# A change to a kernel

A Trainium2 kernel in raw Bass. Each change is traced through the code before it is run; then its result is given, and at the end why.

## The inputs

From the reference program:

~~~python
kernel_name = 'mk_adj_resnorm_d1_adj_r2_ec7791'
_drawn_inputs = setup_inputs
def setup_inputs(seed: int=0):
    np.random.seed(seed)
    _w = jnp.asarray
    def _rec_inputs():
        import jax
        import jax.numpy as jnp
        _gk = jax.random.key(seed)
        x = -9.806e-05 + 1 * jax.random.normal(jax.random.fold_in(_gk, 1), (4096, 64), jnp.float32)
        _a = jax.random.bernoulli(jax.random.fold_in(_gk, 2), 0.000488281, (4096, 4096))
        adj = _a.astype(jnp.int32)
        return (x, adj)
    x, adj = _rec_inputs()
    def _L0_gnn_setup():
        import jax, jax.numpy as jnp
        import numpy as np
        ALPHA = 0.2
        NEG_BIG = -9000000000000000.0
        key = jax.random.key(seed)
        k1, k2, k3, k4, k5 = jax.random.split(key, 5)
        N, M, F_in, F_out = (4096, 4096, 64, 64)
        item_embs = jax.random.normal(k1, (N, F_in), dtype=jnp.float32)
        entity_embs = jax.random.normal(k2, (M, F_in), dtype=jnp.float32)
        adj = jax.random.randint(k3, (N, M), 0, 2, dtype=jnp.int32)
        W = jax.random.normal(k4, (F_in, F_out), dtype=jnp.float32)
        a = jax.random.normal(k5, (2 * F_out, 1), dtype=jnp.float32)
        return {'item_embs': item_embs, 'entity_embs': entity_embs, 'adj': adj, 'W': W, 'a': a}
    _L0_gnn_all = _L0_gnn_setup()
    _L0_gnn_in = {k: v for k, v in _L0_gnn_all.items() if k in ('entity_embs', 'W', 'a')}
    del _L0_gnn_all
    return {'x': x, 'adj': adj, 'L0_gnn_entity_embs': _L0_gnn_in['entity_embs'], 'L0_gnn_W': _L0_gnn_in['W'], 'L0_gnn_a': _L0_gnn_in['a']}
def setup_inputs(seed=0):
    import zlib
    import numpy as np
    out = dict(_drawn_inputs(seed))
    spreads = {}
    factors = {}
    for name, (base, spread) in spreads.items():
        noise = np.random.default_rng([zlib.crc32(name.encode()), seed]).standard_normal(out[name].shape)
        drawn = base * np.exp(spread * noise) if base else spread * noise
        out[name] = jnp.asarray(drawn.astype(out[name].dtype))
    for name, factor in factors.items():
        out[name] = (out[name] * factor).astype(out[name].dtype)
    return out
~~~

## The kernel

This version passes the check below.

~~~python
from contextlib import ExitStack
import concourse.bass as bass
from concourse import mybir
ALU = mybir.AluOpType
ACT = mybir.ActivationFunctionType
BF16 = mybir.dt.bfloat16
F32 = mybir.dt.float32
I32 = mybir.dt.int32
U16 = mybir.dt.uint16
AX_X = mybir.AxisListType.X
RMAX = bass.bass_isa.ReduceOp.max
P = 128
ALPHA = 0.2
EPS = 1e-5
WALL = 2.0 ** 90
LEVELS = 65000.0
WIDTHS = (512, 1024, 1024, 1024, 512)
def gat_layernorm(nc: bass.Bass, adj_t, x_t, x_rows, ent_t, ent_rows, w_t, a_cols, out):
    F, NJ = ent_t.shape
    NI = x_t.shape[1]
    WIDTH = WIDTHS
    BLOCKS, IB = len(WIDTH), max(WIDTH)
    START = [sum(WIDTH[:b]) for b in range(BLOCKS)]
    TILES = NJ // P
    PAIRS = TILES // 2
    CH = IB // P
    C_ALL = NI // P
    FE = F + 2
    BANK = 512
    BC = 4
    LAG = 3
    RING = PAIRS + LAG + 3
    AHEAD = 2
    PEEL = LAG + 7
    PR = 4
    with ExitStack() as ctx:
        def sb(name, shape, dt):
            return ctx.enter_context(nc.sbuf_tensor(name, shape, dt))
        def sem(name):
            return ctx.enter_context(nc.semaphore(name))
        aux = ctx.enter_context(nc.psum_tensor("aux", [P, 4 * BANK], F32))
        numer = [ctx.enter_context(nc.psum_tensor(f"numer{i}", [P, IB], F32)) for i in range(2)]
        adj_in = sb("adj_in", [P, 2, 2 * IB], I32)
        walls = sb("walls", [P, RING * 2 * IB], BF16)
        level = sb("level", [P, 2, IB], U16)
        top = sb("top", [P, 2, IB], U16)
        topf = sb("topf", [P, IB], F32)
        diag_a = topf[:, :].rearrange("p (c j) -> p c j", j=P)
        diag_b = sb("diag_b", [P, CH, P], F32)
        row_a = sb("row_a", [P, 2, IB], F32)
        row_b = sb("row_b", [P, 2, IB], F32)
        z = sb("z", [P, 4, IB], F32)
        masked = sb("masked", [P, 2, IB], F32)
        prob = sb("prob", [P, PR, IB], F32)
        ZR = 4
        ent = sb("ent", [P, TILES * FE], F32)
        ent3 = ent[:, :].rearrange("p (t f) -> p t f", f=FE)
        xr = sb("xr", [P, C_ALL, F], F32)
        numer_sb = sb("numer_sb", [P, IB], F32)
        ident = sb("ident", [P, P], F32)
        ones = sb("ones", [P, P], F32)
        wt = sb("wt", [F, F], F32)
        ac = sb("ac", [F, 2], F32)
        wa = sb("wa", [F, 2], F32)
        s2 = sb("s2", [P, TILES], F32)
        s2_08 = sb("s2_08", [P, TILES], F32)
        s2_02 = sb("s2_02", [P, TILES], F32)
        s2_lev = sb("s2_lev", [P, TILES], F32)
        s1 = sb("s1", [P, C_ALL], F32)
        ext = sb("ext", [P, 2], F32)
        gext = sb("gext", [P, 2], F32)
        sc = sb("sc", [P, 4], F32)
        q = sb("q", [P, CH], F32)
        mu = sb("mu", [P, CH], F32)
        sm = sb("sm", [P, CH], F32)
        mx = sb("mx", [P, CH], F32)
        col_a = sb("col_a", [P, CH], F32)
        col_b = sb("col_b", [P, CH], F32)
        bare = sb("bare", [P, C_ALL], F32)
        ent_sum = sb("ent_sum", [P, FE], F32)
        uniform = sb("uniform", [P, CH, FE], F32)
        rden = sb("rden", [P, CH], F32)
        h = sb("h", [P, CH, F], F32)
        neg = sb("neg", [P, CH, F], F32)
        eneg = neg
        y = sb("y", [P, CH, F], F32)
        sq = neg
        mean = sb("mean", [P, CH], F32)
        var = sb("var", [P, CH], F32)
        rstd = sb("rstd", [P, CH], F32)
        wall_col = sb("wall_col", [P, 1], F32)
        half = sb("half", [P, CH], F32)
        yout = neg
        tview = walls[:, (RING - 8) * 2 * IB:RING * 2 * IB].bitcast(F32)
        entT = tview[0:F, 0:NJ]
        xT = tview[0:F, NJ:NJ + NI]
        adj_loaded = [sem(f"adj_loaded{i}") for i in range(2)]
        w_loaded = sem("w_loaded")
        entT_loaded = sem("entT_loaded")
        xT_loaded = sem("xT_loaded")
        ent_loaded = sem("ent_loaded")
        x_loaded = sem("x_loaded")
        out_stored = sem("out_stored")
        ones_made = sem("ones_made")
        ident_zero = sem("ident_zero")
        ident_made = sem("ident_made")
        pad_made = sem("pad_made")
        wall_made = sem("wall_made")
        half_made = sem("half_made")
        wa_mm = sem("wa_mm")
        wa_made = sem("wa_made")
        s2_mm = sem("s2_mm")
        s1_mm = sem("s1_mm")
        sum_mm = sem("sum_mm")
        setup = sem("setup")
        ext_made = sem("ext_made")
        gext_made = sem("gext_made")
        sum_made = sem("sum_made")
        walls_made = sem("walls_made")
        level_made = sem("level_made")
        top_made = sem("top_made")
        z_made = sem("z_made")
        masked_made = sem("masked_made")
        prob_made = sem("prob_made")
        prob_used = sem("prob_used")
        topf_made = sem("topf_made")
        topT_made = sem("topT_made")
        col = sem("col")
        diag_made = sem("diag_made")
        rows_mm = sem("rows_mm")
        rows_made = sem("rows_made")
        numer_copied = sem("numer_copied")
        numerT_made = sem("numerT_made")
        uniform_made = sem("uniform_made")
        fin = sem("fin")
        eneg_made = sem("eneg_made")
        sq_made = sem("sq_made")
        rstd_made = sem("rstd_made")
        COLS = 7
        FINS = 13
        NEG_AT, Y_AT, VAR_AT = 5, 10, 12
        def slot(b, v, t=0, n=2):
            s = ((PAIRS * b + v) % RING) * (2 * IB)
            return walls[:, bass.ds(s + t * WIDTH[b], n * WIDTH[b])]
        def steps(eng, do):
            for k in range(BLOCKS + 2):
                for u in range(PEEL):
                    do(k, u)
                if k <= BLOCKS:
                    with eng.Fori(PEEL // 2, PAIRS // 2) as w:
                        do(k, w * 2)
                        do(k, w * 2 + 1, 1)
        def second(k, u, lag=LAG):
            early = isinstance(u, int) and u < lag
            b, v = (k - 2, u + PAIRS - lag) if early else (k - 1, u - lag)
            return (b, v) if 0 <= b < BLOCKS else None
        block = ctx.enter_context(nc.Block())
        @block.sync
        def _(sp):
            sp.dma_start(wt[:, :], w_t).then_inc(w_loaded, 16)
            sp.dma_start(ac[:, :], a_cols).then_inc(w_loaded, 16)
            sp.dma_start(entT, ent_t).then_inc(entT_loaded, 16)
            def load(k, u, odd):
                if not (k == 0 and isinstance(u, int) and u < 2):
                    sp.wait_ge(walls_made, PAIRS * k + u - 1)
                w = WIDTH[k]
                src = adj_t[NJ * START[k]:NJ * (START[k] + w)].rearrange("(v p m) -> v p m", p=P, m=2 * w)
                src = src[bass.ds(u, 1)].rearrange("v p m -> (v p) m")
                sp.dma_start(adj_in[:, odd, 0:2 * w], src).then_inc(adj_loaded[odd], 16)
            load(0, 0, 0)
            sp.dma_start(xT, x_t).then_inc(xT_loaded, 16)
            load(0, 1, 1)
            sp.dma_start(ent3[:, :, 0:F], ent_rows).then_inc(ent_loaded, 16)
            sp.dma_start(xr[:, :, :], x_rows).then_inc(x_loaded, 16)
            for k in range(BLOCKS + 2):
                if k < BLOCKS:
                    with sp.Fori(1 if k == 0 else 0, 3 * PAIRS // 8) as w:
                        load(k, w * 2, 0)
                        load(k, w * 2 + 1, 1)
                if k >= 2:
                    b = k - 2
                    sp.wait_ge(fin, FINS * (b + 1))
                    here = slice(START[b] // P, (START[b] + WIDTH[b]) // P)
                    sp.dma_start(out[:, here, :], yout[:, 0:WIDTH[b] // P, :]).then_inc(out_stored, 16)
                if k < BLOCKS:
                    with sp.Fori(3 * PAIRS // 8, PAIRS // 2) as w:
                        load(k, w * 2, 0)
                        load(k, w * 2 + 1, 1)
            sp.wait_ge(out_stored, 16 * BLOCKS)
        @block.scalar
        def _(act):
            def step(k, u, odd=None):
                odd = u % 2 if odd is None and isinstance(u, int) else (odd or 0)
                g = PAIRS * k + u
                if k < BLOCKS:
                    act.wait_ge(adj_loaded[odd], 16 * (PAIRS // 2 * k + 1) + 8 * (u - odd))
                    if k >= 2 or (k == 1 and not (isinstance(u, int) and u < RING - PAIRS)):
                        act.wait_ge(masked_made, 2 * (g - RING + 1))
                    nc.scalar.activation(slot(k, u), adj_in[:, odd, 0:2 * WIDTH[k]], ACT.Relu,
                                         bias=wall_col[:, :], scale=-WALL).then_inc(walls_made, 1)
                if second(k, u, LAG + AHEAD):
                    b, v = second(k, u, LAG + AHEAD)
                    place = 2 * ((odd + LAG + AHEAD) % 2)
                    for t in range(2):
                        n = TILES * b + 2 * v + t
                        act.wait_ge(masked_made, n + 1)
                        if not (b == 0 and isinstance(v, int) and v < PR // 2):
                            act.wait_ge(prob_used, n + 1 - PR)
                        nc.scalar.activation(prob[:, place + t, 0:WIDTH[b]], masked[:, t, 0:WIDTH[b]], ACT.Exp,
                                             bias=s2_02[:, bass.ds(2 * v + t, 1)]).then_inc(prob_made, 1)
                if 1 <= k <= BLOCKS and isinstance(u, int) and u == AHEAD + 1:
                    w = WIDTH[k - 1]
                    act.wait_ge(rows_mm, k)
                    nc.scalar.copy(row_a[:, (k - 1) % 2, 0:w], aux[:, 0:w]).then_inc(rows_made, 1)
                    nc.scalar.copy(row_b[:, (k - 1) % 2, 0:w], aux[:, IB:IB + w]).then_inc(rows_made, 1)
                if k >= 2 and isinstance(u, int):
                    b = k - 2
                    w, ch = WIDTH[b], WIDTH[b] // P
                    if u == LAG + AHEAD:
                        act.wait_ge(prob_used, TILES * (b + 1))
                        if b >= 1:
                            act.wait_ge(numerT_made, b)
                        nc.scalar.copy(numer_sb[0:FE, 0:w], numer[b % 2][0:FE, 0:w]).then_inc(numer_copied, 1)
                    if u == LAG + AHEAD + 2:
                        act.wait_ge(fin, FINS * b + NEG_AT)
                        nc.scalar.activation(eneg[:, 0:ch, :], neg[:, 0:ch, :], ACT.Exp).then_inc(eneg_made, 1)
                    if u == LAG + AHEAD + 3:
                        act.wait_ge(fin, FINS * b + Y_AT)
                        nc.scalar.activation(sq[:, 0:ch, :], y[:, 0:ch, :], ACT.Square).then_inc(sq_made, 1)
                if k == 0 and isinstance(u, int) and u == PEEL - 1:
                    act.wait_ge(s1_mm, 1)
            act.wait_ge(wall_made, 1)
            steps(act, step)
        @block.gpsimd
        def _(pool):
            nc.gpsimd.memset(ident[:, :], 0.0).then_inc(ident_zero, 1)
            pool.wait_ge(ident_zero, 1)
            nc.gpsimd.affine_select(out=ident[:, :], in_=ident[:, :], compare_op=ALU.not_equal, fill=1.0, base=0,
                                    pattern=[[-1, P]], channel_multiplier=1).then_inc(ident_made, 1)
            nc.gpsimd.memset(ent3[:, :, F:FE], 1.0).then_inc(pad_made, 1)
            nc.gpsimd.memset(half[:, :], -0.5).then_inc(half_made, 1)
            pool.wait_ge(ext_made, 2)
            nc.gpsimd.partition_all_reduce(gext[:, :], ext[:, :], P, RMAX).then_inc(gext_made, 1)
            def step(k, u, odd=None):
                odd = u % 2 if odd is None and isinstance(u, int) else (odd or 0)
                if k >= 2 and isinstance(u, int) and u == LAG:
                    b = k - 2
                    pool.wait_ge(sum_made, 1)
                    pool.wait_ge(col, COLS * (b + 1))
                    ch, c0 = WIDTH[b] // P, START[b] // P
                    nc.gpsimd.tensor_tensor(uniform[:, 0:ch, :],
                                            bare[:, c0:c0 + ch].unsqueeze(2).to_broadcast([P, ch, FE]),
                                            ent_sum[:, :].unsqueeze(1).to_broadcast([P, ch, FE]),
                                            ALU.mult).then_inc(uniform_made, 1)
                if second(k, u):
                    b, v = second(k, u)
                    for t in range(2):
                        n = TILES * b + 2 * v + t
                        pool.wait_ge(z_made, n + 1)
                        if not (b == 0 and isinstance(v, int) and v == 0):
                            pool.wait_ge(prob_made, n - 1)
                        nc.gpsimd.tensor_tensor(masked[:, t, 0:WIDTH[b]], z[:, 2 * ((odd + LAG) % 2) + t, 0:WIDTH[b]],
                                                slot(b, v, t, 1),
                                                ALU.subtract).then_inc(masked_made, 1)
                if k >= 2 and isinstance(u, int) and u == LAG + 4:
                    b = k - 2
                    pool.wait_ge(fin, FINS * b + VAR_AT)
                    ch = WIDTH[b] // P
                    nc.gpsimd.tensor_tensor(rstd[:, 0:ch], var[:, 0:ch], half[:, 0:ch], ALU.pow).then_inc(rstd_made, 1)
            steps(pool, step)
        @block.vector
        def _(dve):
            n_setup = [0]
            def link(ins):
                n_setup[0] += 1
                ins.then_inc(setup, 1)
                dve.wait_ge(setup, n_setup[0])
            nc.vector.memset(wall_col[:, :], WALL).then_inc(wall_made, 1)
            nc.vector.memset(ones[:, :], 1.0).then_inc(ones_made, 1)
            dve.wait_ge(wa_mm, 1)
            nc.vector.tensor_copy(wa[:, :], aux[0:F, BANK:BANK + 2]).then_inc(wa_made, 1)
            dve.wait_ge(s2_mm, 1)
            link(nc.vector.tensor_copy(s2[:, :], aux[:, 0:TILES]))
            nc.vector.tensor_reduce(ext[:, 0:1], s2[:, :], AX_X, ALU.max).then_inc(ext_made, 1)
            link(nc.vector.tensor_scalar(s2_lev[:, :], s2[:, :], -1.0, None, ALU.mult))
            nc.vector.tensor_reduce(ext[:, 1:2], s2_lev[:, :], AX_X, ALU.max).then_inc(ext_made, 1)
            nc.vector.tensor_scalar(s2_08[:, :], s2[:, :], 1.0 - ALPHA, None, ALU.mult)
            link(nc.vector.tensor_scalar(s2_02[:, :], s2[:, :], ALPHA, None, ALU.mult))
            dve.wait_ge(gext_made, 1)
            link(nc.vector.tensor_tensor(sc[:, 0:1], gext[:, 0:1], gext[:, 1:2], ALU.add))
            link(nc.vector.tensor_scalar(sc[:, 1:2], sc[:, 0:1], 1e-6, 1.0 / LEVELS, ALU.max, ALU.mult))
            link(nc.vector.reciprocal(sc[:, 2:3], sc[:, 1:2]))
            link(nc.vector.tensor_scalar(s2_lev[:, :], s2[:, :], gext[:, 1:2], sc[:, 2:3], ALU.add, ALU.mult))
            link(nc.vector.tensor_scalar(s2_lev[:, :], s2_lev[:, :], 1.0, None, ALU.add))
            def top_ends(b):
                dve.wait_ge(top_made, (PAIRS - 1) * (b + 1))
                if b >= 1:
                    dve.wait_ge(rows_mm, b)
                w = WIDTH[b]
                nc.vector.tensor_tensor(topf[:, 0:w], top[:, 0, 0:w], top[:, 1, 0:w], ALU.max).then_inc(topf_made, 1)
            def columns(b):
                n = [COLS * b]
                def chain(ins):
                    n[0] += 1
                    ins.then_inc(col, 1)
                    dve.wait_ge(col, n[0])
                ch, c0 = WIDTH[b] // P, START[b] // P
                here = slice(c0, c0 + ch)
                dve.wait_ge(topT_made, b + 1)
                chain(nc.vector.tensor_reduce(q[:, 0:ch], aux[:, 0:WIDTH[b]].rearrange("p (c j) -> p c j", j=P), AX_X, ALU.max))
                chain(nc.vector.tensor_scalar(bare[:, here], q[:, 0:ch], 0.0, None, ALU.is_equal))
                chain(nc.vector.tensor_scalar(mu[:, 0:ch], q[:, 0:ch], sc[:, 1:2], gext[:, 1:2], ALU.mult, ALU.subtract))
                chain(nc.vector.tensor_tensor(sm[:, 0:ch], mu[:, 0:ch], s1[:, here], ALU.add))
                chain(nc.vector.scalar_tensor_tensor(out=mx[:, 0:ch], in0=sm[:, 0:ch], scalar=ALPHA, in1=sm[:, 0:ch],
                                                     op0=ALU.mult, op1=ALU.max))
                chain(nc.vector.tensor_tensor(col_a[:, 0:ch], s1[:, here], mx[:, 0:ch], ALU.subtract))
                chain(nc.vector.scalar_tensor_tensor(out=col_b[:, 0:ch], in0=s1[:, here], scalar=ALPHA, in1=mx[:, 0:ch],
                                                     op0=ALU.mult, op1=ALU.subtract))
                if b == 0:
                    dve.wait_ge(ident_made, 1)
                for d, c in ((diag_a, col_a), (diag_b, col_b)):
                    nc.vector.tensor_tensor(d[:, 0:ch, :], ident[:, :].unsqueeze(1).to_broadcast([P, ch, P]),
                                            c[:, 0:ch].unsqueeze(2).to_broadcast([P, ch, P]),
                                            ALU.mult).then_inc(diag_made, 1)
            def finish(b, part):
                n = [FINS * b + {0: 0, 1: NEG_AT, 2: Y_AT, 3: VAR_AT}[part]]
                def chain(ins, hold=True):
                    n[0] += 1
                    ins.then_inc(fin, 1)
                    if hold:
                        dve.wait_ge(fin, n[0])
                ch, c0 = WIDTH[b] // P, START[b] // P
                wide = [P, ch, F]
                xs = xr[:, c0:c0 + ch, :]
                if part == 0:
                    dve.wait_ge(numerT_made, b + 1)
                    dve.wait_ge(uniform_made, b + 1)
                    banks, per = ch // BC, BC * FE
                    tr = aux[:, 0:banks * BANK].rearrange("p (a r) -> p a r", r=BANK)[:, :, 0:per]
                    uni = uniform[:, 0:ch, :].rearrange("p (a c) f -> p a (c f)", a=banks)
                    chain(nc.vector.tensor_tensor(uni, tr, uni, ALU.add))
                    chain(nc.vector.reciprocal(rden[:, 0:ch].unsqueeze(2), uniform[:, 0:ch, F:F + 1]))
                    chain(nc.vector.tensor_tensor(h[:, 0:ch, :], uniform[:, 0:ch, 0:F], rden[:, 0:ch].unsqueeze(2).to_broadcast(wide),
                                                  ALU.mult))
                    if b == 0:
                        dve.wait_ge(x_loaded, 16)
                    chain(nc.vector.tensor_tensor(h[:, 0:ch, :], h[:, 0:ch, :], xs, ALU.add))
                    if b >= 1:
                        dve.wait_ge(out_stored, 16 * b)
                    chain(nc.vector.tensor_scalar(neg[:, 0:ch, :], h[:, 0:ch, :], 0.0, None, ALU.min), hold=False)
                if part == 1:
                    dve.wait_ge(eneg_made, b + 1)
                    chain(nc.vector.scalar_tensor_tensor(out=h[:, 0:ch, :], in0=h[:, 0:ch, :], scalar=0.0, in1=eneg[:, 0:ch, :],
                                                         op0=ALU.max, op1=ALU.add))
                    chain(nc.vector.scalar_tensor_tensor(out=h[:, 0:ch, :], in0=h[:, 0:ch, :], scalar=-1.0, in1=xs,
                                                         op0=ALU.add, op1=ALU.add))
                    chain(nc.vector.tensor_reduce(mean[:, 0:ch], h[:, 0:ch, :], AX_X, ALU.add))
                    chain(nc.vector.tensor_scalar(mean[:, 0:ch], mean[:, 0:ch], 1.0 / F, None, ALU.mult))
                    chain(nc.vector.tensor_tensor(y[:, 0:ch, :], h[:, 0:ch, :], mean[:, 0:ch].unsqueeze(2).to_broadcast(wide),
                                                  ALU.subtract), hold=False)
                if part == 2:
                    dve.wait_ge(sq_made, b + 1)
                    chain(nc.vector.tensor_reduce(var[:, 0:ch], sq[:, 0:ch, :], AX_X, ALU.add))
                    chain(nc.vector.tensor_scalar(var[:, 0:ch], var[:, 0:ch], 1.0 / F, EPS, ALU.mult, ALU.add), hold=False)
                if part == 3:
                    dve.wait_ge(rstd_made, b + 1)
                    chain(nc.vector.tensor_tensor(yout[:, 0:ch, :], y[:, 0:ch, :],
                                                  rstd[:, 0:ch].unsqueeze(2).to_broadcast(wide), ALU.mult), hold=False)
            def step(k, u, odd=None):
                g = PAIRS * k + u
                fixed = isinstance(u, int)
                odd = u % 2 if odd is None and fixed else (odd or 0)
                if 1 <= k <= BLOCKS and fixed and u == 0:
                    top_ends(k - 1)
                if k < BLOCKS:
                    dve.wait_ge(walls_made, g + 1)
                    first = fixed and u == 0
                    dst = top if first else level
                    if first and k >= 1:
                        dve.wait_ge(topf_made, k)
                    if not first and not (k == 0 and fixed and u == 1):
                        dve.wait_ge(top_made, (PAIRS - 1) * k + u - 1)
                    for t in range(2):
                        nc.vector.tensor_scalar(dst[:, t, 0:WIDTH[k]], slot(k, u, t, 1), 0.0, s2_lev[:, bass.ds(2 * u + t, 1)],
                                                ALU.is_equal, ALU.mult).then_inc(level_made, 1)
                sec = second(k, u)
                for t in range(2):
                    if sec:
                        b, v = sec
                        n = TILES * b + 2 * v + t
                        if fixed and v == 0 and t == 0:
                            dve.wait_ge(rows_made, 2 * (b + 1))
                        if not (b == 0 and fixed and v < ZR // 2):
                            dve.wait_ge(masked_made, n + 1 - ZR)
                        nc.vector.scalar_tensor_tensor(out=z[:, 2 * ((odd + LAG) % 2) + t, 0:WIDTH[b]],
                                                       in0=row_a[:, b % 2, 0:WIDTH[b]],
                                                       scalar=s2_08[:, bass.ds(2 * v + t, 1)], in1=row_b[:, b % 2, 0:WIDTH[b]],
                                                       op0=ALU.add, op1=ALU.max).then_inc(z_made, 1)
                    if t == 0 and k < BLOCKS and not first:
                        dve.wait_ge(level_made, 2 * (g + 1))
                        now = top[:, :, 0:WIDTH[k]]
                        nc.vector.tensor_tensor(now, now, level[:, :, 0:WIDTH[k]],
                                                ALU.max).then_inc(top_made, 1)
                if 1 <= k <= BLOCKS and fixed and u == 1:
                    columns(k - 1)
                if k >= 2 and fixed and LAG + 1 <= u <= LAG + 4:
                    finish(k - 2, u - LAG - 1)
                if k == 0 and fixed and u == PEEL - 1:
                    dve.wait_ge(s1_mm, 1)
                    link(nc.vector.tensor_copy(s1[:, :], aux[:, 3 * BANK:3 * BANK + C_ALL]))
                    dve.wait_ge(sum_mm, 1)
                    nc.vector.tensor_copy(ent_sum[:, :], aux[:, 2 * BANK:2 * BANK + FE]).then_inc(sum_made, 1)
            steps(dve, step)
        @block.tensor
        def _(pe):
            pe.wait_ge(w_loaded, 32)
            nc.tensor.matmul(aux[0:F, BANK:BANK + 2], wt[:, :], ac[:, :], start=True, stop=True).then_inc(wa_mm, 1)
            pe.wait_ge(wa_made, 1)
            pe.wait_ge(entT_loaded, 16)
            for t in range(TILES):
                mm = nc.tensor.matmul(aux[:, t:t + 1], entT[:, t * P:(t + 1) * P], wa[:, 1:2], start=True, stop=True)
            mm.then_inc(s2_mm, 1)
            pe.wait_ge(xT_loaded, 16)
            for t in range(C_ALL):
                mm = nc.tensor.matmul(aux[:, 3 * BANK + t:3 * BANK + t + 1], xT[:, t * P:(t + 1) * P], wa[:, 0:1],
                                      start=True, stop=True)
            mm.then_inc(s1_mm, 1)
            pe.wait_ge(ent_loaded, 16)
            pe.wait_ge(pad_made, 1)
            pe.wait_ge(ones_made, 1)
            for t in range(TILES):
                mm = nc.tensor.matmul(aux[:, 2 * BANK:2 * BANK + FE], ones[:, :], ent3[:, t, :],
                                      start=(t == 0), stop=(t == TILES - 1))
            mm.then_inc(sum_mm, 1)
            pe.wait_ge(ident_made, 1)
            def step(k, u, odd=None):
                fixed = isinstance(u, int)
                odd = u % 2 if odd is None and fixed else (odd or 0)
                if 1 <= k <= BLOCKS and fixed and u == 0:
                    b = k - 1
                    pe.wait_ge(topf_made, b + 1)
                    if b == 0:
                        pe.wait_ge(sum_made, 1)
                    if b >= 2:
                        pe.wait_ge(fin, FINS * (b - 2) + 1)
                    for c in range(WIDTH[b] // P):
                        mm = nc.tensor.transpose(aux[:, c * P:(c + 1) * P], topf[:, c * P:(c + 1) * P], ident[:, :])
                    mm.then_inc(topT_made, 1)
                if k >= 2 and fixed and u == LAG + 1:
                    b = k - 2
                    pe.wait_ge(numer_copied, b + 1)
                    if k <= BLOCKS:
                        pe.wait_ge(rows_made, 2 * k)
                    if b >= 1:
                        pe.wait_ge(fin, FINS * (b - 1) + 1)
                    for c in range(WIDTH[b] // P):
                        at = c // BC * BANK + c % BC * FE
                        mm = nc.tensor.transpose(aux[:, at:at + FE], numer_sb[0:FE, c * P:(c + 1) * P],
                                                 ident[0:FE, 0:FE])
                    mm.then_inc(numerT_made, 1)
                if second(k, u):
                    b, v = second(k, u)
                    first = fixed and v == 0
                    last = fixed and v == PAIRS - 1
                    for t in range(2):
                        pe.wait_ge(prob_made, TILES * b + 2 * v + t + 1)
                        if first and t == 0 and b >= 2:
                            pe.wait_ge(numer_copied, b - 1)
                        for i in range(WIDTH[b] // BANK):
                            mm = nc.tensor.matmul(numer[b % 2][0:FE, i * BANK:(i + 1) * BANK],
                                                  ent[:, bass.ds((2 * v + t) * FE, FE)],
                                                  prob[:, 2 * ((odd + LAG) % 2) + t, i * BANK:(i + 1) * BANK],
                                                  start=first and t == 0, stop=last and t == 1)
                        mm.then_inc(prob_used, 1)
                if 1 <= k <= BLOCKS and fixed and u == 1:
                    b = k - 1
                    pe.wait_ge(diag_made, 2 * (b + 1))
                    for r, d in enumerate((diag_a, diag_b)):
                        dflat = d[:, :, :].rearrange("p c j -> p (c j)")
                        for i in range(WIDTH[b] // BANK):
                            mm = nc.tensor.matmul(aux[:, r * IB + i * BANK:r * IB + (i + 1) * BANK], ones[:, :],
                                                  dflat[:, i * BANK:(i + 1) * BANK], start=True, stop=True)
                    mm.then_inc(rows_mm, 1)
            for k in range(BLOCKS + 2):
                for u in range(PAIRS if k <= BLOCKS else PEEL):
                    step(k, u)
def kernel(x, adj, L0_gnn_entity_embs, L0_gnn_W, L0_gnn_a):
    import numpy as np
    import concourse.bacc as bacc
    from concourse.bass_utils import run_bass_kernel_spmd
    x, adj, ent, w, a = (np.asarray(v) for v in (x, adj, L0_gnn_entity_embs, L0_gnn_W, L0_gnn_a))
    n_i, n_j = adj.shape
    f = w.shape[1]
    pairs = n_j // 256
    cut = [sum(WIDTHS[:b]) for b in range(len(WIDTHS) + 1)]
    assert cut[-1] == n_i
    arrays = {
        "adj_t": np.concatenate([adj[lo:hi].reshape(hi - lo, pairs, 2, 128).transpose(1, 3, 2, 0).reshape(-1)
                                 for lo, hi in zip(cut, cut[1:])]),
        "x_t": x.T,
        "x_rows": x.reshape(n_i // 128, 128, f).transpose(1, 0, 2),
        "ent_t": ent.T,
        "ent_rows": ent.reshape(n_j // 128, 128, f).transpose(1, 0, 2),
        "w_t": w.T,
        "a_cols": a.reshape(2, f).T,
    }
    arrays = {k: np.ascontiguousarray(v) for k, v in arrays.items()}
    nc = bacc.Bacc("TRN2", target_bir_lowering=False, num_devices=1)
    args = {k: nc.dram_tensor(k, v.shape, mybir.dt.from_np(v.dtype), kind="ExternalInput").ap()
            for k, v in arrays.items()}
    out = nc.dram_tensor("out", (128, n_i // 128, f), F32, kind="ExternalOutput").ap()
    gat_layernorm(nc, out=out, **args)
    r = run_bass_kernel_spmd(nc, [arrays], core_ids=[0])
    return r.results[0]["out"].transpose(1, 0, 2).reshape(n_i, f)
~~~

## The check

Each version is built for the chip and then run in the instruction-level simulator with its race detector on. The run must end, and the outputs must be finite and agree with the reference within bounds. A version can fail by a data race, a semaphore race, a deadlock, NaN or inf, wrong values, a read of memory that it has not written, or a refusal by the build. The simulator fills memory that was never written with NaN and refuses most reads of bytes that still belong to an earlier tile.

## Change 1, to the kernel above

~~~diff
--- before.py
+++ after.py
@@ -16,8 +16,7 @@
 LEVELS = 65000.0
 WIDTHS = (512, 1024, 1024, 1024, 512)
 def gat_layernorm(nc: bass.Bass, adj_t, x_t, x_rows, ent_t, ent_rows, w_t, a_cols, out):
-    F, NJ = ent_t.shape
-    NI = x_t.shape[1]
+    NJ, NI, F = 2 * ent_t.shape[1], 2 * x_t.shape[1], w_t.shape[0]
     WIDTH = WIDTHS
     BLOCKS, IB = len(WIDTH), max(WIDTH)
     START = [sum(WIDTH[:b]) for b in range(BLOCKS)]
@@ -28,10 +27,10 @@
     FE = F + 2
     BANK = 512
     BC = 4
-    LAG = 3
+    LAG = 4
     RING = PAIRS + LAG + 3
     AHEAD = 2
-    PEEL = LAG + 7
+    PEEL = LAG + 8
     PR = 4
     with ExitStack() as ctx:
         def sb(name, shape, dt):
@@ -56,12 +55,12 @@
         ent = sb("ent", [P, TILES * FE], F32)
         ent3 = ent[:, :].rearrange("p (t f) -> p t f", f=FE)
         xr = sb("xr", [P, C_ALL, F], F32)
-        numer_sb = sb("numer_sb", [P, IB], F32)
+        numer_sb = diag_b[:, :, :].rearrange("p c j -> p (c j)")
         ident = sb("ident", [P, P], F32)
         ones = sb("ones", [P, P], F32)
         wt = sb("wt", [F, F], F32)
         ac = sb("ac", [F, 2], F32)
-        wa = sb("wa", [F, 2], F32)
+        wa = sb("wa", [P, 2], F32)
         s2 = sb("s2", [P, TILES], F32)
         s2_08 = sb("s2_08", [P, TILES], F32)
         s2_02 = sb("s2_02", [P, TILES], F32)
@@ -91,14 +90,15 @@
         wall_col = sb("wall_col", [P, 1], F32)
         half = sb("half", [P, CH], F32)
         yout = neg
-        tview = walls[:, (RING - 8) * 2 * IB:RING * 2 * IB].bitcast(F32)
-        entT = tview[0:F, 0:NJ]
-        xT = tview[0:F, NJ:NJ + NI]
+        tview = walls[:, (RING - 4) * 2 * IB:RING * 2 * IB].bitcast(F32)
+        entT = tview[:, 0:NJ // 2]
+        xT = tview[:, NJ // 2:(NJ + NI) // 2]
         adj_loaded = [sem(f"adj_loaded{i}") for i in range(2)]
         w_loaded = sem("w_loaded")
         entT_loaded = sem("entT_loaded")
         xT_loaded = sem("xT_loaded")
         ent_loaded = sem("ent_loaded")
+        ent_made = sem("ent_made")
         x_loaded = sem("x_loaded")
         out_stored = sem("out_stored")
         ones_made = sem("ones_made")
@@ -159,7 +159,7 @@
         def _(sp):
             sp.dma_start(wt[:, :], w_t).then_inc(w_loaded, 16)
             sp.dma_start(ac[:, :], a_cols).then_inc(w_loaded, 16)
-            sp.dma_start(entT, ent_t).then_inc(entT_loaded, 16)
+            sp.dma_start(entT[:, :], ent_t).then_inc(entT_loaded, 16)
             def load(k, u, odd):
                 if not (k == 0 and isinstance(u, int) and u < 2):
                     sp.wait_ge(walls_made, PAIRS * k + u - 1)
@@ -168,15 +168,19 @@
                 src = src[bass.ds(u, 1)].rearrange("v p m -> (v p) m")
                 sp.dma_start(adj_in[:, odd, 0:2 * w], src).then_inc(adj_loaded[odd], 16)
             load(0, 0, 0)
-            sp.dma_start(xT, x_t).then_inc(xT_loaded, 16)
             load(0, 1, 1)
-            sp.dma_start(ent3[:, :, 0:F], ent_rows).then_inc(ent_loaded, 16)
-            sp.dma_start(xr[:, :, :], x_rows).then_inc(x_loaded, 16)
+            sp.dma_start(xT[:, :], x_t).then_inc(xT_loaded, 16)
+            load(0, 2, 0)
+            load(0, 3, 1)
+            sp.dma_start(xr[:, 0:TILES, :], ent_rows).then_inc(ent_loaded, 16)
             for k in range(BLOCKS + 2):
                 if k < BLOCKS:
-                    with sp.Fori(1 if k == 0 else 0, 3 * PAIRS // 8) as w:
+                    with sp.Fori(2 if k == 0 else 0, 3 * PAIRS // 8) as w:
                         load(k, w * 2, 0)
                         load(k, w * 2 + 1, 1)
+                if k == 1:
+                    sp.wait_ge(ent_made, 1)
+                    sp.dma_start(xr[:, :, :], x_rows).then_inc(x_loaded, 16)
                 if k >= 2:
                     b = k - 2
                     sp.wait_ge(fin, FINS * (b + 1))
@@ -192,6 +196,25 @@
             def step(k, u, odd=None):
                 odd = u % 2 if odd is None and isinstance(u, int) else (odd or 0)
                 g = PAIRS * k + u
+                if 1 <= k <= BLOCKS and isinstance(u, int) and u == AHEAD + 3:
+                    w = WIDTH[k - 1]
+                    act.wait_ge(rows_mm, k)
+                    nc.scalar.copy(row_a[:, (k - 1) % 2, 0:w], aux[:, 0:w]).then_inc(rows_made, 1)
+                    nc.scalar.copy(row_b[:, (k - 1) % 2, 0:w], aux[:, IB:IB + w]).then_inc(rows_made, 1)
+                if k >= 2 and isinstance(u, int):
+                    b = k - 2
+                    w, ch = WIDTH[b], WIDTH[b] // P
+                    if u == LAG + AHEAD + 2:
+                        act.wait_ge(prob_used, TILES * (b + 1))
+                        if b >= 1:
+                            act.wait_ge(numerT_made, b)
+                        nc.scalar.copy(numer_sb[0:FE, 0:w], numer[b % 2][0:FE, 0:w]).then_inc(numer_copied, 1)
+                    if u == LAG + AHEAD + 3:
+                        act.wait_ge(fin, FINS * b + NEG_AT)
+                        nc.scalar.activation(eneg[:, 0:ch, :], neg[:, 0:ch, :], ACT.Exp).then_inc(eneg_made, 1)
+                    if u == LAG + AHEAD + 4:
+                        act.wait_ge(fin, FINS * b + Y_AT)
+                        nc.scalar.activation(sq[:, 0:ch, :], y[:, 0:ch, :], ACT.Square).then_inc(sq_made, 1)
                 if k < BLOCKS:
                     act.wait_ge(adj_loaded[odd], 16 * (PAIRS // 2 * k + 1) + 8 * (u - odd))
                     if k >= 2 or (k == 1 and not (isinstance(u, int) and u < RING - PAIRS)):
@@ -208,25 +231,6 @@
                             act.wait_ge(prob_used, n + 1 - PR)
                         nc.scalar.activation(prob[:, place + t, 0:WIDTH[b]], masked[:, t, 0:WIDTH[b]], ACT.Exp,
                                              bias=s2_02[:, bass.ds(2 * v + t, 1)]).then_inc(prob_made, 1)
-                if 1 <= k <= BLOCKS and isinstance(u, int) and u == AHEAD + 1:
-                    w = WIDTH[k - 1]
-                    act.wait_ge(rows_mm, k)
-                    nc.scalar.copy(row_a[:, (k - 1) % 2, 0:w], aux[:, 0:w]).then_inc(rows_made, 1)
-                    nc.scalar.copy(row_b[:, (k - 1) % 2, 0:w], aux[:, IB:IB + w]).then_inc(rows_made, 1)
-                if k >= 2 and isinstance(u, int):
-                    b = k - 2
-                    w, ch = WIDTH[b], WIDTH[b] // P
-                    if u == LAG + AHEAD:
-                        act.wait_ge(prob_used, TILES * (b + 1))
-                        if b >= 1:
-                            act.wait_ge(numerT_made, b)
-                        nc.scalar.copy(numer_sb[0:FE, 0:w], numer[b % 2][0:FE, 0:w]).then_inc(numer_copied, 1)
-                    if u == LAG + AHEAD + 2:
-                        act.wait_ge(fin, FINS * b + NEG_AT)
-                        nc.scalar.activation(eneg[:, 0:ch, :], neg[:, 0:ch, :], ACT.Exp).then_inc(eneg_made, 1)
-                    if u == LAG + AHEAD + 3:
-                        act.wait_ge(fin, FINS * b + Y_AT)
-                        nc.scalar.activation(sq[:, 0:ch, :], y[:, 0:ch, :], ACT.Square).then_inc(sq_made, 1)
                 if k == 0 and isinstance(u, int) and u == PEEL - 1:
                     act.wait_ge(s1_mm, 1)
             act.wait_ge(wall_made, 1)
@@ -241,6 +245,8 @@
             nc.gpsimd.memset(half[:, :], -0.5).then_inc(half_made, 1)
             pool.wait_ge(ext_made, 2)
             nc.gpsimd.partition_all_reduce(gext[:, :], ext[:, :], P, RMAX).then_inc(gext_made, 1)
+            pool.wait_ge(ent_loaded, 16)
+            nc.gpsimd.tensor_copy(ent3[:, :, 0:F], xr[:, 0:TILES, :]).then_inc(ent_made, 1)
             def step(k, u, odd=None):
                 odd = u % 2 if odd is None and isinstance(u, int) else (odd or 0)
                 if k >= 2 and isinstance(u, int) and u == LAG:
@@ -252,6 +258,11 @@
                                             bare[:, c0:c0 + ch].unsqueeze(2).to_broadcast([P, ch, FE]),
                                             ent_sum[:, :].unsqueeze(1).to_broadcast([P, ch, FE]),
                                             ALU.mult).then_inc(uniform_made, 1)
+                if k >= 2 and isinstance(u, int) and u == LAG + 5:
+                    b = k - 2
+                    pool.wait_ge(fin, FINS * b + VAR_AT)
+                    ch = WIDTH[b] // P
+                    nc.gpsimd.tensor_tensor(rstd[:, 0:ch], var[:, 0:ch], half[:, 0:ch], ALU.pow).then_inc(rstd_made, 1)
                 if second(k, u):
                     b, v = second(k, u)
                     for t in range(2):
@@ -262,11 +273,6 @@
                         nc.gpsimd.tensor_tensor(masked[:, t, 0:WIDTH[b]], z[:, 2 * ((odd + LAG) % 2) + t, 0:WIDTH[b]],
                                                 slot(b, v, t, 1),
                                                 ALU.subtract).then_inc(masked_made, 1)
-                if k >= 2 and isinstance(u, int) and u == LAG + 4:
-                    b = k - 2
-                    pool.wait_ge(fin, FINS * b + VAR_AT)
-                    ch = WIDTH[b] // P
-                    nc.gpsimd.tensor_tensor(rstd[:, 0:ch], var[:, 0:ch], half[:, 0:ch], ALU.pow).then_inc(rstd_made, 1)
             steps(pool, step)
         @block.vector
         def _(dve):
@@ -278,7 +284,7 @@
             nc.vector.memset(wall_col[:, :], WALL).then_inc(wall_made, 1)
             nc.vector.memset(ones[:, :], 1.0).then_inc(ones_made, 1)
             dve.wait_ge(wa_mm, 1)
-            nc.vector.tensor_copy(wa[:, :], aux[0:F, BANK:BANK + 2]).then_inc(wa_made, 1)
+            nc.vector.tensor_copy(wa[:, :], aux[:, BANK:BANK + 2]).then_inc(wa_made, 1)
             dve.wait_ge(s2_mm, 1)
             link(nc.vector.tensor_copy(s2[:, :], aux[:, 0:TILES]))
             nc.vector.tensor_reduce(ext[:, 0:1], s2[:, :], AX_X, ALU.max).then_inc(ext_made, 1)
@@ -403,8 +409,8 @@
                                                 ALU.max).then_inc(top_made, 1)
                 if 1 <= k <= BLOCKS and fixed and u == 1:
                     columns(k - 1)
-                if k >= 2 and fixed and LAG + 1 <= u <= LAG + 4:
-                    finish(k - 2, u - LAG - 1)
+                if k >= 2 and fixed and LAG + 2 <= u <= LAG + 5:
+                    finish(k - 2, u - LAG - 2)
                 if k == 0 and fixed and u == PEEL - 1:
                     dve.wait_ge(s1_mm, 1)
                     link(nc.vector.tensor_copy(s1[:, :], aux[:, 3 * BANK:3 * BANK + C_ALL]))
@@ -414,18 +420,22 @@
         @block.tensor
         def _(pe):
             pe.wait_ge(w_loaded, 32)
-            nc.tensor.matmul(aux[0:F, BANK:BANK + 2], wt[:, :], ac[:, :], start=True, stop=True).then_inc(wa_mm, 1)
+            nc.tensor.matmul(aux[0:F, BANK:BANK + 2], wt[:, :], ac[:, :], start=True, stop=True)
+            nc.tensor.matmul(aux[F:P, BANK:BANK + 2], wt[:, :], ac[:, :], start=True, stop=True).then_inc(wa_mm, 1)
             pe.wait_ge(wa_made, 1)
             pe.wait_ge(entT_loaded, 16)
             for t in range(TILES):
-                mm = nc.tensor.matmul(aux[:, t:t + 1], entT[:, t * P:(t + 1) * P], wa[:, 1:2], start=True, stop=True)
+                lo, at = F * (t // (TILES // 2)), t % (TILES // 2) * P
+                mm = nc.tensor.matmul(aux[:, t:t + 1], entT[lo:lo + F, at:at + P], wa[lo:lo + F, 1:2],
+                                      start=True, stop=True)
             mm.then_inc(s2_mm, 1)
             pe.wait_ge(xT_loaded, 16)
             for t in range(C_ALL):
-                mm = nc.tensor.matmul(aux[:, 3 * BANK + t:3 * BANK + t + 1], xT[:, t * P:(t + 1) * P], wa[:, 0:1],
+                lo, at = F * (t // (C_ALL // 2)), t % (C_ALL // 2) * P
+                mm = nc.tensor.matmul(aux[:, 3 * BANK + t:3 * BANK + t + 1], xT[lo:lo + F, at:at + P], wa[lo:lo + F, 0:1],
                                       start=True, stop=True)
             mm.then_inc(s1_mm, 1)
-            pe.wait_ge(ent_loaded, 16)
+            pe.wait_ge(ent_made, 1)
             pe.wait_ge(pad_made, 1)
             pe.wait_ge(ones_made, 1)
             for t in range(TILES):
@@ -446,6 +456,15 @@
                     for c in range(WIDTH[b] // P):
                         mm = nc.tensor.transpose(aux[:, c * P:(c + 1) * P], topf[:, c * P:(c + 1) * P], ident[:, :])
                     mm.then_inc(topT_made, 1)
+                if 1 <= k <= BLOCKS and fixed and u == 1:
+                    b = k - 1
+                    pe.wait_ge(diag_made, 2 * (b + 1))
+                    for r, d in enumerate((diag_a, diag_b)):
+                        dflat = d[:, :, :].rearrange("p c j -> p (c j)")
+                        for i in range(WIDTH[b] // BANK):
+                            mm = nc.tensor.matmul(aux[:, r * IB + i * BANK:r * IB + (i + 1) * BANK], ones[:, :],
+                                                  dflat[:, i * BANK:(i + 1) * BANK], start=True, stop=True)
+                    mm.then_inc(rows_mm, 1)
                 if k >= 2 and fixed and u == LAG + 1:
                     b = k - 2
                     pe.wait_ge(numer_copied, b + 1)
@@ -472,15 +491,6 @@
                                                   prob[:, 2 * ((odd + LAG) % 2) + t, i * BANK:(i + 1) * BANK],
                                                   start=first and t == 0, stop=last and t == 1)
                         mm.then_inc(prob_used, 1)
-                if 1 <= k <= BLOCKS and fixed and u == 1:
-                    b = k - 1
-                    pe.wait_ge(diag_made, 2 * (b + 1))
-                    for r, d in enumerate((diag_a, diag_b)):
-                        dflat = d[:, :, :].rearrange("p c j -> p (c j)")
-                        for i in range(WIDTH[b] // BANK):
-                            mm = nc.tensor.matmul(aux[:, r * IB + i * BANK:r * IB + (i + 1) * BANK], ones[:, :],
-                                                  dflat[:, i * BANK:(i + 1) * BANK], start=True, stop=True)
-                    mm.then_inc(rows_mm, 1)
             for k in range(BLOCKS + 2):
                 for u in range(PAIRS if k <= BLOCKS else PEEL):
                     step(k, u)
@@ -497,9 +507,9 @@
     arrays = {
         "adj_t": np.concatenate([adj[lo:hi].reshape(hi - lo, pairs, 2, 128).transpose(1, 3, 2, 0).reshape(-1)
                                  for lo, hi in zip(cut, cut[1:])]),
-        "x_t": x.T,
+        "x_t": x.reshape(2, n_i // 2, f).transpose(0, 2, 1).reshape(2 * f, n_i // 2),
         "x_rows": x.reshape(n_i // 128, 128, f).transpose(1, 0, 2),
-        "ent_t": ent.T,
+        "ent_t": ent.reshape(2, n_j // 2, f).transpose(0, 2, 1).reshape(2 * f, n_j // 2),
         "ent_rows": ent.reshape(n_j // 128, 128, f).transpose(1, 0, 2),
         "w_t": w.T,
         "a_cols": a.reshape(2, f).T,
~~~

### Trace

1. The diff, hunk by hunk.
- Shapes: NJ = NI = 4096, F = 64, from the folded inputs [128, 2048].
- LAG 3→4, RING 22→23, PEEL 10→12. TILES = 32, PAIRS = 16.
- `numer_sb` aliases `diag_b`; `wa` becomes [128, 2].
- `tview` covers walls slots 19..22 on 128 partitions; new semaphore `ent_made`.
- SP: `ent_rows` lands in `xr`, loads 2 and 3 are peeled, `x_rows` loads at k == 1.
- ACT: extra work moves ahead of the Relu, to u = 5 (rows), 8 (numer copy), 9 (eneg), 10 (sq).
- Pool: copy `xr` → `ent3`; `rstd` moves to the head of u = 9.
- DVE: `wa` copy on 128 partitions; `finish` parts at u = 6, 7, 8, 9.
- PE: second `wa` matmul, split s2/s1 matmuls, wait on `ent_made`, rows matmuls moved up in u = 1.
- Host: `x_t` and `ent_t` folded.

2. Space. `walls` grows one slot, 4096 B, and `numer_sb` frees 4096 B; `wa` keeps 8 B per partition. Net growth is nil. `tview` is 4·2048·2 = 16384 B = 4096 fp32, two halves of 2048.

3. Setup operands. The second `wa` matmul writes `aux[64:128]`, starting at a quadrant boundary. For t = 16..31, `lo` = 64, so `entT[64:128]` and `wa[64:128]` both start at partition 64. t = 15 uses rows 0:64 and t = 16 rows 64:128, both into bank 0, partitions 0..127, with no semaphore between. The Trainium skill, "PSUM — Partial Sum Buffer", says different row tiles cannot access one bank at the same time and software must synchronise them. This is a possible bank conflict; s1 repeats it in bank 3. Whether the detector flags two PE writes, the Trainium skill does not say.

4. `xr` reuse. Pool copies after `pool.wait_ge(ent_loaded, 16)`; SP overwrites `xr` after `sp.wait_ge(ent_made, 1)`; DVE reads after `x_loaded`. PE waits `ent_made` and `pad_made`. The memset and the copy write disjoint columns. Each access has its wait.

5. Lags. ACT uses `second(k, u, LAG + AHEAD)`, lag 6: at u < 6 it does v = u+10 of block k−2, at u ≥ 6 it does v = u−6 of block k−1. DVE, Pool and PE use lag 4: v = u−4 for u ≥ 4. The first block with finish work is k = 2, b = 0; the streaming block is then 1, with n = 32 + 2v + t.

6. Rows at u = 5. DVE step (k, 4) issues level, needing `walls_made` ≥ 16k+5, the Relu of ACT u = 4. Then `dve.wait_ge(rows_made, 2 * (b + 1))` needs ACT's head of u = 5, which needs `rows_mm` ≥ k from PE u = 1. ACT must finish u = 4 first: Exp of block k−2, v = 14, needing masked from Pool u = 2 and `prob_used` for v = 12 from PE u = 0. All are earlier steps, so this link resolves.

7. ACT reaching u = 8 at k = 2. The numer copy is now the first thing in ACT step (2, 8). ACT must first issue step (2, 7), whose Exp is block 1, v = 1, n = 34 and 35. For n = 34: `act.wait_ge(prob_used, n + 1 - PR)` = 31; for n = 35: 32. Block 0 ends at `prob_used` = 32, given by PE step (2, 3), v = 15. `masked_made` ≥ 36 needs Pool step (2, 5), z from DVE step (2, 5). DVE u = 5 has no `finish` and needs only the Relu of ACT u = 5 and masked ≥ 32. So ACT reaches u = 8; `prob_used` ≥ 32 holds; `numer_copied` becomes 1.

8. PE. Step (2, 4) consumes v = 0 (prob_made 33, 34 from ACT u = 6). Step (2, 5) waits `numer_copied` ≥ 1 from ACT u = 8 and `rows_made` ≥ 4, then transposes; `numerT_made` = 1. Step 7 showed ACT u = 7 needs nothing from PE u = 5.

9. ACT u = 8 remainder and u = 9. Relu g = 40 needs `masked_made` ≥ 2·(40−23+1) = 36, met. Exp v = 2, n = 36, 37 needs masked ≥ 38 (Pool u = 6, z from DVE u = 6, which comes before `finish` in that step and needs Relu u = 6) and `prob_used` ≥ 34, met by PE u = 4. ACT u = 9 begins with `act.wait_ge(fin, NEG_AT)` = 5, from DVE part 0 at the end of u = 6, needing `numerT_made` 1, `uniform_made` 1 and, for b = 0, `x_loaded` 16. All are met, so `eneg_made` = 1.

10. DVE u = 7: level needs Relu u = 7; z v = 3 needs masked ≥ 35, 36; part 1 waits `eneg_made` 1 and gives fin = 10. ACT u = 9: Relu needs masked ≥ 38; Exp v = 3 needs masked ≥ 40, Pool u = 7, with z from DVE u = 7 and `prob_made` ≥ 38 from ACT u = 8. `prob_used` ≥ 36 comes from PE u = 5. ACT u = 10 then squares after fin ≥ 10.

11. DVE u = 8: z v = 4 (n = 40, 41), part 2 after `sq_made`, fin = 12. Pool u = 8 needs `prob_made` ≥ 40 from ACT u = 9. Pool u = 9 head: fin ≥ 12, `rstd`. DVE u = 9: z needs masked ≥ 40, part 3 waits `rstd_made`. No cycle. At k = 6, PEEL = 12 covers u up to 10.

12. The alias `numer_sb` = `diag_b`. ACT's copy at (k, 8) overwrites what PE's rows matmuls read at (k, 1). For k ≤ 5, ACT passed `act.wait_ge(rows_mm, k)` at u = 5; for k = 6, `rows_mm` ≥ 5 was seen at k = 5. DVE's next write of `diag_b`, at (k+1, 1), follows its wait on `numerT_made` ≥ k−1 at (k, 6), which covers PE's read. Both directions are ordered.

13. `aux`. For k ≤ 5, PE numer transposes wait `rows_made` ≥ 2k. The next top transposes at (k+1, 0), b = k, wait fin ≥ 13(k−2)+1, part 0's read. Rows matmuls wait `diag_made`, issued after the chained reduce. Ordered.

14. `neg`/`sq`/`yout`: eneg after fin 5, sq after fin 10, yout after `rstd_made`, which follows fin 12. `numer[b % 2]` reuse waits `numer_copied` ≥ b−1 at PE (b+1, 4), from ACT (b, 8).

15. Ring. Relu g overwrites the slot of g−23 after masked ≥ 2(g−22), which covers pair g−23. Slots 19..22 are first written at k = 1, u = 3..6, after ACT's `s1_mm` wait at (0, 11). Loop parities: w runs 6..7, u = 12..15, `place` = 2·(odd % 2) on ACT for v = u−6 and on PE for v = u−4; both equal 2·(v % 2). SP's `x_rows` load at k = 1 precedes its use, and the store waits fin ≥ 13 after load u = 5, while ACT needs loads up to u = 10 before `finish` completes.

16. That last point: at k = 2 SP issues loads w = 0..5, since `3 * PAIRS // 8` = 6, so u = 0..11, correcting step 15. Load u = 11 needs `walls_made` ≥ 42, Relu u = 9. Finish needs Relu only to u = 9. SP then waits fin ≥ 13, which arrives.

17. Weighing. No wait cycle and no unordered SBUF alias was found. The riskiest SBUF access is the copy into `diag_b`, closed by `act.wait_ge(rows_mm, k)`. The open item is step 3: PE writes from row tiles 0 and 64 go back to back into one bank and the same quadrants with no semaphore, which the skill names as a collision. It occurs first, in setup, on every run of the instruction stream. The forecast is a PSUM bank conflict, with a pass as the main alternative.

Verdict before the run: it fails with a data race (chance of passing: 45 in 100).

### Result

The version failed with a data race.

~~~text
PsumBankConflict: PSUM bank conflict (core 0): PE WRITE(aux) and the earlier PE WRITE(aux) both use PSUM bank 0, partitions 0-31, and nothing orders them: the earlier instruction is PE instruction #18 and engine PE is only synchronized with PE instructions through #2. PSUM collision: two Tensor Engine matmuls from different row tiles (stationary operands at SBUF partitions 0 and 64, tiling mode 64x128) write the same PSUM bank quadrant (partitions 0-127 and 0-127) without ordering. The PE array runs different row tiles of one tiling mode concurrently; on trn2 this is NRT error 1004 (PSUM_COLLISION) at 4 or more fp32 columns per matmul and silently wrong sums at 1-2 columns.
Prior Instruction I-3761 :  PE Matmult out=[dt.float32@aux_set+15:[[2048, 128], [1, 1]]] in=[dt.float32@wa_set+1:[[2, 64], [1, 1]], dt.float32@walls_set+21376:[[23552, 64], [1, 128]]] start_tensor_calc=True stop_tensor_calc=True tile_size=(64, 128) tile_position=(0, 0) 
Current Instruction I-3762 :  PE Matmult out=[dt.float32@aux_set+16:[[2048, 128], [1, 1]]] in=[dt.float32@wa_set+129:[[2, 64], [1, 1]], dt.float32@walls_set+1526784:[[23552, 64], [1, 128]]] start_tensor_calc=True stop_tensor_calc=True tile_size=(64, 128) tile_position=(64, 0) 
~~~

## Trying a fix

Step 3 found it: I-3761 is t = 15 (`aux_set+15`, row tile 0), I-3762 is t = 16 (`aux_set+16`, row tile 64), both bank 0. A repair here can wait for the first half's completion; the s1 loop needs a repair too, in bank 3.

~~~diff
--- before.py
+++ after.py
@@ -233,5 +233,5 @@
                                              bias=s2_02[:, bass.ds(2 * v + t, 1)]).then_inc(prob_made, 1)
                 if k == 0 and isinstance(u, int) and u == PEEL - 1:
-                    act.wait_ge(s1_mm, 1)
+                    act.wait_ge(s1_mm, 2)
             act.wait_ge(wall_made, 1)
             steps(act, step)
@@ -286,5 +286,5 @@
             dve.wait_ge(wa_mm, 1)
             nc.vector.tensor_copy(wa[:, :], aux[:, BANK:BANK + 2]).then_inc(wa_made, 1)
-            dve.wait_ge(s2_mm, 1)
+            dve.wait_ge(s2_mm, 2)
             link(nc.vector.tensor_copy(s2[:, :], aux[:, 0:TILES]))
             nc.vector.tensor_reduce(ext[:, 0:1], s2[:, :], AX_X, ALU.max).then_inc(ext_made, 1)
@@ -413,5 +413,5 @@
                     finish(k - 2, u - LAG - 2)
                 if k == 0 and fixed and u == PEEL - 1:
-                    dve.wait_ge(s1_mm, 1)
+                    dve.wait_ge(s1_mm, 2)
                     link(nc.vector.tensor_copy(s1[:, :], aux[:, 3 * BANK:3 * BANK + C_ALL]))
                     dve.wait_ge(sum_mm, 1)
@@ -427,4 +427,7 @@
             for t in range(TILES):
                 lo, at = F * (t // (TILES // 2)), t % (TILES // 2) * P
+                if t == TILES // 2:
+                    mm.then_inc(s2_mm, 1)
+                    pe.wait_ge(s2_mm, 1)
                 mm = nc.tensor.matmul(aux[:, t:t + 1], entT[lo:lo + F, at:at + P], wa[lo:lo + F, 1:2],
                                       start=True, stop=True)
@@ -433,4 +436,7 @@
             for t in range(C_ALL):
                 lo, at = F * (t // (C_ALL // 2)), t % (C_ALL // 2) * P
+                if t == C_ALL // 2:
+                    mm.then_inc(s1_mm, 1)
+                    pe.wait_ge(s1_mm, 1)
                 mm = nc.tensor.matmul(aux[:, 3 * BANK + t:3 * BANK + t + 1], xT[lo:lo + F, at:at + P], wa[lo:lo + F, 0:1],
                                       start=True, stop=True)
~~~

Each loop's row tile 64 now starts after row tile 0's last matmul has signalled, so banks 0 and 3 are ordered. Both semaphores now end at 2, and the DVE and ACT readers wait for 2; PE's second increment follows its own wait for 1. The folded `wa` matmuls share row tile 0 and need nothing. The remaining risk is a fault later in the stream, in the moved steps or the `diag_b` alias, where the recount finds no cycle or open access. Chance of passing: 84 in 100.

The patched version passed the check.

The run confirms that ordering the row tiles clears the conflict, with matching outputs; it was not run on a chip. The patch cures the fault: the first row tile-64 matmul of each loop waits for row tile 0's last. It gives up the overlap of the two row tiles, which another PSUM bank for the second half would keep. The s1 hunk stays unproven alone, since the failing run stopped in the s2 loop.

## Why change 1 failed

The Trainium skill, "PSUM — Partial Sum Buffer", gives the rule that decides: matmuls of different row tiles must not access one PSUM bank at once, and software must order them. Before change 1 the s2 and s1 matmuls all read partitions `0:F`, one row tile, so queue order was enough. A chip would be harmed too: these matmuls write one column each, where that page reports silently wrong sums.

The trace in hindsight. The forecast was right. Step 3 decided it, and the result settles its doubt whether two PE writes are flagged. Its second site, s1 in bank 3, has its own wait in the patched version.

Step 15's "after load u = 5" and "loads up to u = 10" were false; step 16 corrected them to u = 11 and u = 9.

To carry over. When a change spreads the contraction operands of matmuls over more than one row tile, as here over partitions 0 and 64, check that matmuls of different row tiles of one tiling mode write different PSUM banks or quadrants, or have a wait or an explicit drain between them; queue order on PE does not keep such row tiles apart.
